# A change to a kernel

A Trainium2 kernel in Tile. Each change is traced through the code before it is run; then its result is given, and at the end why.

## The inputs

The reference program's inputs, by name, type and shape:

~~~text
L0_attn_u: float32 [2, 1024, 1024]
L0_attn_Lambda_ri: float32 [64, 2]
L0_attn_p_ri: float32 [64, 2]
L0_attn_q_ri: float32 [64, 2]
L0_attn_Vc_ri: float32 [64, 64, 2]
L0_attn_Ct_ri: float32 [1, 64, 2]
L0_attn_Bp: float32 [64, 1]
L0_attn_D: float32 [1]
L0_attn_log_step: float32 [1]
L0_ffn_gate_qweight: int32 [128, 2752]
L0_ffn_gate_scales: float32 [8, 2752]
L0_ffn_gate_qzeros: int32 [8, 344]
L0_ffn_gate_g_idx: int32 [1024]
L0_ffn_up_qweight: int32 [128, 2752]
L0_ffn_up_scales: float32 [8, 2752]
L0_ffn_up_qzeros: int32 [8, 344]
L0_ffn_up_g_idx: int32 [1024]
L0_ffn_down_qweight: int32 [344, 1024]
L0_ffn_down_scales: float32 [21, 1024]
L0_ffn_down_qzeros: int32 [21, 128]
L0_ffn_down_g_idx: int32 [2752]
~~~

## The kernel

This version passes the check below. Parts that the changes do not touch are left out, as marked.

~~~python
import math
from contextlib import ExitStack
import concourse.bass as bass
import concourse.tile as tile
from concourse import mybir
from concourse.masks import make_identity
from concourse._compat import with_exitstack
F32 = mybir.dt.float32
BF16 = mybir.dt.bfloat16
F16 = mybir.dt.float16
I32 = mybir.dt.int32
I8 = mybir.dt.int8
U8 = mybir.dt.uint8
U16 = mybir.dt.uint16
F32R = mybir.dt.float32r
AF = mybir.ActivationFunctionType
ALU = mybir.AluOpType
AX = mybir.AxisListType
ET = mybir.EngineType
PSUM = bass.MemoryType.PSUM
DRAM = bass.MemoryType.DRAM
P = 128
HID = 1024
INTER = 2752
TOK = 2048
TB = 512
NT = TB // P
NC = HID // P
NF = (INTER + P - 1) // P
GK = 8
GD = 21
TW = 6
WIDE = INTER // P
HALF = INTER - WIDE * P
WAVES = [list(range(3 * w, 3 * w + 3)) for w in range(5)] + [[15, 16], [17, 18], [19, 20]]
STEPS = [(w, g) for w in range(len(WAVES)) for g in range(GK)]
NH = HID // 512
EIGHT = 8.0
LIFT = 2.0**20
NST = 64
EPS = 1e-5
# ... lines 42 to 44 left out
ROUND = 12582912.0
def width(f):
    return min(P, INTER - f * P)
# ... lines 48 to 79 left out
):
# ... lines 81 to 83 left out
    const = ctx.enter_context(tc.tile_pool(name="const", bufs=1))
    small = ctx.enter_context(tc.tile_pool(name="small", bufs=2))
    xpool = ctx.enter_context(tc.tile_pool(name="x", bufs=10))
    xtpool = ctx.enter_context(tc.tile_pool(name="xT", bufs=1))
    hpool = ctx.enter_context(tc.tile_pool(name="h", bufs=2 * NF))
    wpool = ctx.enter_context(tc.tile_pool(name="w", bufs=5))
    bpool = ctx.enter_context(tc.tile_pool(name="bytes", bufs=6))
    qpool = ctx.enter_context(tc.tile_pool(name="q", bufs=4))
    gpool = ctx.enter_context(tc.tile_pool(name="g", bufs=3))
    hfpool = ctx.enter_context(tc.tile_pool(name="hf", bufs=3))
    ypool = ctx.enter_context(tc.tile_pool(name="y", bufs=4))
    ppool = ctx.enter_context(tc.tile_pool(name="ps", bufs=1, space=PSUM))
    dpool = ctx.enter_context(tc.tile_pool(name="dram", bufs=1, space=DRAM))
    turn_of = list(range(8))
    held = {}
    def bank(name, hold=False):
        i = next(i for i in turn_of if i not in held.values())
        turn_of.remove(i)
        turn_of.append(i)
        tile_ = ppool.tile([P, 512], F32, tag=f"bank{i}", name=name)
        if hold:
            held[id(tile_)] = i
        return tile_
    def acc(name):
        return bank(name, hold=True)
    def give_back(*tiles):
        for tile_ in tiles:
            i = held.pop(id(tile_))
            turn_of.remove(i)
            turn_of.append(i)
    def t4(name):
        return xpool.tile([P, HID], F32, tag="x", name=name)
    def t2(name, dt=F32):
        return hpool.tile([P, 512], dt, tag="h", name=name)
    ident = const.tile([P, P], F32, tag="ident", name="ident")
    make_identity(nc, ident)
    row_t = const.tile([P, 1], F32, tag="row", name="row_t")
    shift_t = const.tile([P, 1], I32, tag="shift", name="shift_t")
    def in_order_of_writing(f, *engines):
# ... lines 123 to 125 left out
        for e in engines:
            last = next((i for i in reversed(written[:start]) if i.engine == e), None)
            for ins in written[start:]:
                if ins.engine == e:
                    if last is not None:
                        tc.add_manual_dep(
# ... lines 132 to 140 left out
    x = {}
    ln = {}
    def load_x(b, src):
        x[b] = []
        for t in range(NT):
            xt = t4(f"x_{b}_{t}")
            nc.sync.dma_start(xt, src[t])
            x[b].append(xt)
    def rows_of(dram, b):
        return [dram[bass.ds(b * TB + t * P, P), :] for t in range(NT)]
    def moments(b, k):
        for _ in moments_by_tile(b, k):
            pass
    def moments_by_tile(b, k):
        name = f"{b}_{k}"
        stats = small.tile([P, NT, 2, 6], F32, tag="stats", name=f"stats_{name}")
        mv = small.tile([P, NT, 2], F32, tag="mv", name=f"mv_{name}")
        for t in range(NT):
            for i in range(2):
                nc.vector.bn_stats(stats[:, t, i, :], x[b][t][:, bass.ts(i, 512)])
            nc.vector.bn_aggr(mv[:, t, :], stats[:, t, :, :].rearrange("p a s -> p (a s)"))
            yield
        guess(b, k, mv)
    def guess(b, k, mv):
        name = f"{b}_{k}"
        ve = small.tile([P, NT], F32, tag="ve", name=f"ve_{name}")
        nc.vector.tensor_scalar(ve, mv[:, :, 1], EPS, None, ALU.add)
        r = small.tile([P, NT], F32, tag="r", name=f"r_{name}")
        half = small.tile([P, NT], I32, tag="half", name=f"half_{name}")
        nc.vector.tensor_scalar(half, ve.bitcast(I32), 1, None, ALU.logical_shift_right)
        nc.vector.tensor_scalar(
            r.bitcast(I32), half, -1.0, float(0x5F3759DF), ALU.mult, ALU.add
        )
        ln[b] = (mv, ve, r)
    def deviations(b, k, factor=1.0):
        mv, ve, r = ln.pop(b)
        e = small.tile([P, NT], F32, tag="e", name=f"e_{b}_{k}")
        for three in (3.0, 12.0, 768.0):
            nc.vector.tensor_tensor(e, r, r, ALU.mult)
            nc.vector.tensor_tensor(e, e, ve, ALU.mult)
            nc.vector.scalar_tensor_tensor(r, e, three, r, ALU.subtract, ALU.mult)
        nc.vector.tensor_scalar(r, r, -factor / 8192, None, ALU.mult)
        for t in range(NT):
            ln[b, t] = (mv[:, t, 0:1], r[:, t : t + 1], k)
        return r
    def normalized(b, t):
        m, r, k = ln[b, t]
        n = t4(f"xn_{b}_{k}_{t}")
        nc.vector.tensor_scalar(n, x[b][t], m, r, ALU.subtract, ALU.mult)
        return n
    def turned(n, name):
        ps = bank(name)
        for k in range(4):
            nc.tensor.transpose(ps[:, bass.ts(k, P)], n[:, bass.ts(k, P)], ident)
        return ps.rearrange("p (c t) -> p c t", c=4)
    pieces = {}
    def turn(b, t, n, half, by_pool=False):
        k = ln[b, t][2]
        if b not in pieces:
            pieces[b] = [
                xtpool.tile([P, NC, TB], dt, tag=f"xT{w}", name=f"xT{w}_{b}_{k}")
                for w, dt in (("h", F32R), ("l", F16))
            ]
        hi, lo = (a[:, 4 * half : 4 * half + 4, bass.ts(t, P)] for a in pieces[b])
        ps = turned(n, f"pt_{b}_{k}_{t}_{half}")
        if by_pool:
            both = gpool.tile([P, TB], F32, tag="g", name=f"turn_{b}_{k}_{t}_{half}")
            both = both.rearrange("p (c t) -> p c t", c=4)
            nc.scalar.copy(both, ps)
            nc.gpsimd.tensor_copy(hi, both)
            nc.gpsimd.tensor_tensor(lo, both, hi.bitcast(F32), ALU.subtract)
        else:
            nc.scalar.copy(hi, ps)
            nc.vector.tensor_tensor(lo, ps, hi.bitcast(F32), ALU.subtract)
    UNITS = 2 * WIDE + 1
    rat = const.tile([P, UNITS, GK], F32, tag="rat", name="rat")
    ratd = const.tile([P, NC, GD], F32, tag="ratd", name="ratd")
    s_gu = const.tile([P, UNITS, GK], F32, tag="s_gu", name="s_gu")
    s_dn = const.tile([P, NC, GD], F32, tag="s_dn", name="s_dn")
    z_dram = dpool.tile([2 * GK, INTER], I32, tag="z", name="z_dram")
    zd_dram = dpool.tile([GD, HID], I32, tag="zd", name="zd_dram")
    ok = const.tile([P, 8], F32, tag="ok", name="ok")
    flag = const.tile([1, 1], I32, tag="flag", name="flag")
    SEG = 8
    SEGD = 4
    def zero_words(which):
        if which:
            n = HID // 8 // SEGD
            z = t2("zq_1").bitcast(I32)[: GD * SEGD, :n]
            nc.sync.dma_start(z, down_qz.rearrange("g (s n) -> (g s) n", s=SEGD))
            return z
        n = INTER // 8 // SEG
        z = t2("zq_0").bitcast(I32)[:, :n]
        for i, src in enumerate((gate_qz, up_qz)):
            own = slice(GK * SEG * i, GK * SEG * (i + 1))
            nc.scalar.dma_start(z[own], src.rearrange("g (s n) -> (g s) n", s=SEG))
        return z
    def unpacked_zeros(tab, z, zi):
        p, n = z.shape
        for k in range(8):
            nc.vector.tensor_scalar(
                zi.rearrange("p (a k) -> p k a", k=8)[:, k, :],
                z,
                4 * k,
                15,
                ALU.logical_shift_right,
                ALU.bitwise_and,
            )
        nc.vector.tensor_scalar(
            tab.bitcast(U16).rearrange("p (n k) -> p n k", k=2),
            zi.unsqueeze(2).to_broadcast([p, 8 * n, 2]),
            -8.0 * 257,
            120.0 * 257,
            ALU.mult,
            ALU.add,
        )
    def zero_points(which, z):
        p, n = z.shape
        zi, tab = (t2(f"{a}_{which}").bitcast(I32)[:p, : 8 * n] for a in ("zi", "ztab"))
        unpacked_zeros(tab, z, zi)
        dst, seg = (zd_dram, SEGD) if which else (z_dram, SEG)
        nc.sync.dma_start(dst.rearrange("g (s n) -> (g s) n", s=seg), tab)
    def inverse(inv, s, name):
        sq = t2(f"sq_{name}")[:, : s.shape[1]]
        nc.vector.tensor_tensor(sq, s, s, ALU.mult)
        nc.vector.scalar_tensor_tensor(inv, sq, 2.0**-60, s, ALU.is_lt, ALU.add)
        nc.vector.reciprocal(inv, inv)
    def scale_rows(k0, k1, queue=nc.sync):
        n = k1 - k0
        row = t4(f"srow_{k0}") if n > 4 else t2(f"srow_{k0}")
        for m, src in enumerate((gate_s, up_s)):
            queue.dma_start(row[m * GK : (m + 1) * GK, : n * P], src[:, k0 * P : k1 * P])
        if k1 < WIDE:
            return row, None
        half = t2("srow_half")
        for m, src in enumerate((gate_s, up_s)):
            queue.dma_start(half[:GK, m * HALF : (m + 1) * HALF], src[:, WIDE * P :])
        return row, half
    def scales(k0, k1, rows):
        n = k1 - k0
        row, half = rows
        ps = bank(f"ps_s{k0}")
        u0, u1 = 2 * k0, 2 * k1
# ... lines 284 to 287 left out
        if k1 == WIDE:
            nc.tensor.transpose(ps[:, bass.ts(2 * n, GK)], half[:GK, :P], ident[:GK, :GK])
            u1 = UNITS
        s = s_gu[:, u0:u1]
# ... lines 292 to 294 left out
        inverse(inv, flat(s), k0)
        own = rat[:, u0:u1]
        inv = inv.rearrange("p (u g) -> p u g", g=GK)
        nc.vector.tensor_tensor(own[:, :, : GK - 1], s[:, :, : GK - 1], inv[:, :, 1:], ALU.mult)
        nc.vector.tensor_scalar(
            own[:, :, GK - 1 :], s[:, :, GK - 1 :], 1.0 / (EIGHT * LIFT), None, ALU.mult
        )
    def scales_down():
        ps = bank("ps_d")
        for i in range(2):
            row = t2(f"drow_{i}")
            nc.sync.dma_start(row[:GD], down_s[:, bass.ts(i, 512)])
            for k in range(4):
                nc.tensor.transpose(
                    ps[:, bass.ts(4 * i + k, GD)], row[:GD, bass.ts(k, P)], ident[:GD, :GD]
                )
        n = NC * GD
        flat = s_dn.rearrange("p c g -> p (c g)")
        nc.vector.tensor_copy(flat, ps[:, :n])
        inv = t2("inv_d")[:, :n]
        inverse(inv, flat, "d")
        inv = inv.rearrange("p (c g) -> p c g", c=NC)
        nc.vector.tensor_tensor(
            ratd[:, :, : GD - 1], s_dn[:, :, : GD - 1], inv[:, :, 1:], ALU.mult
# ... lines 319 to 322 left out
    def in_range(s, col):
        n = s.shape[1]
        sq = t2(f"rs_{col}")[:, :n]
        nc.vector.tensor_tensor(sq, s, s, ALU.mult)
        for k, (op, lim) in enumerate(((ALU.is_ge, 2.0**-60), (ALU.is_le, 2.0**60))):
            t = t2(f"rg_{col}_{k}")[:, :n]
            nc.vector.tensor_scalar(t, sq, lim, None, op)
            nc.vector.tensor_reduce(ok[:, col + k : col + k + 1], t, AX.X, ALU.min)
    def in_order():
        nc.gpsimd.memset(ok, 1.0)
        in_range(s_gu.rearrange("p u g -> p (u g)"), 0)
        in_range(s_dn.rearrange("p c g -> p (c g)"), 2)
        ix = t4("ix")
        for dst, src, o in ((row_t, c_row, HID - 2), (shift_t.bitcast(F32), c_shift.bitcast(F32), HID - 1)):
            nc.sync.dma_start(ix[:, o : o + 1], src)
            nc.gpsimd.tensor_copy(dst, ix[:, o : o + 1])
# ... lines 339 to 344 left out
        nc.sync.dma_start(raw[full : full + 1, 2, : INTER - full * P], down_idx[full * P :].unsqueeze(0))
        f = t4("ixf")[:32, : 3 * P].rearrange("p (i k) -> p i k", i=3)
        nc.vector.tensor_copy(f, raw)
        nc.vector.tensor_scalar(f, f, float(GD - 1), None, ALU.min)
        want = small.tile([32, 1], F32, tag="want", name="want")
# ... lines 350 to 355 left out
        all_ok = small.tile([P, 1], F32, tag="all_ok", name="all_ok")
        nc.vector.tensor_reduce(all_ok, ok[:, 0:6], AX.X, ALU.min)
        ps = bank("ps_ok")
        nc.tensor.matmul(ps[:1, :1], all_ok, ok[:, 6:7], start=True, stop=True)
        nc.vector.tensor_scalar(flag, ps[:1, :1], P - 0.5, None, ALU.is_lt)
    def units(w):
        got = [2 * f + i for i in range(2) for f in WAVES[w]]
        return got + [2 * WIDE] * (w == len(WAVES) - 1)
    width_of = lambda w: len(units(w)) * P
    w_q = [
        dpool.tile([HID, width_of(w)], I8, tag=f"wq{w}", name=f"wq{w}") for w in range(len(WAVES))
    ]
    wd_q = [dpool.tile([INTER, 512], I8, tag=f"wdq{a}", name=f"wdq{a}") for a in range(NH)]
    def columns(w):
        f0, f1 = WAVES[w][0], WAVES[w][-1] + 1
        got = [(i, f0 * P, f1 * P) for i in range(2)]
        if w == len(WAVES) - 1:
            got += [(i, WIDE * P, INTER) for i in range(2)]
        o = 0
        for i, lo, hi in got:
            yield slice(o, o + hi - lo), i, lo, hi
            o += hi - lo
    first_tile = bpool.tile([P, width_of(0)], I8, tag="b", name="b_0_0")
    minus_128 = const.tile([P, 1], F32, tag="minus_128", name="minus_128")
    packed = {}
    NIBBLES = 0x78787878
    def fetch(w, queues=(nc.sync, nc.sync)):
        raw = t4(f"raw_{w}").bitcast(I32)[:, : width_of(w)]
        for own, i, lo, hi in columns(w):
            queues[i].dma_start(raw[:, own], (gate_qw, up_qw)[i][:, lo:hi])
        packed[w] = [raw, None]
    def fetch_zeros(w):
        z = t4(f"z_{w}").bitcast(I32)[:, : width_of(w)]
        for own, i, lo, hi in columns(w):
            src = z_dram[GK * i : GK * i + GK, lo:hi]
            nc.sync.dma_start(z[:, own], src.unsqueeze(1).to_broadcast([GK, 16, hi - lo]))
        packed[w][1] = z
    def first_zero_words():
        n = width_of(0) // 8
        z = t2("zq_first").bitcast(I32)[:, :n]
        for queue, (own, i, lo, hi) in zip((nc.sync, nc.scalar), columns(0)):
            own = slice(own.start // 8, own.stop // 8)
            src = (gate_qz, up_qz)[i][:, lo // 8 : hi // 8]
            wide = src.unsqueeze(1).to_broadcast([GK, 16, own.stop - own.start])
            queue.dma_start(z[:, own], wide)
        return z
    def first_split(zq):
        n = width_of(0)
        z, zi, even = (t4(f"{a}_w0").bitcast(I32)[:, :n] for a in ("z", "zi", "even"))
        raw = packed.pop(0)[0]
        unpacked_zeros(z, zq, zi)
# ... lines 407 to 411 left out
        nc.vector.tensor_scalar(both, both, 0x8080, None, ALU.bitwise_xor)
        def rest():
            upper = even.bitcast(U16).rearrange("p (n k) -> p n k", k=2)[:, :, 1]
            nc.vector.tensor_scalar(upper, upper, 0x8080, None, ALU.bitwise_xor)
        def dequantize(j):
            q = t2(f"q_0_{j}").bitcast(I8)[:, :n]
            view = lambda a, dt: a.bitcast(dt).rearrange("p (n k) -> p k n", k=4)[:, j // 2, :]
            if j in (0, 2):
                nc.scalar.activation(q, view(even, U8), AF.Identity, bias=minus_128)
            else:
                nc.gpsimd.tensor_copy(q, view(raw if j % 2 else even, I8))
            nc.sync.dma_start(first_tile[j:P:8], q[: P // 8])
            queue = nc.sync if j in (0, 2) else nc.gpsimd
            queue.dma_start(w_q[0].rearrange("(r j) n -> j r n", j=8)[j], q)
        return rest, dequantize
    def signed_bytes(key, raw, even, z):
        view = lambda a: a.bitcast(I8).rearrange("p (n k) -> p k n", k=4)
        packed[key] = view(even), view(raw)
        shifts = (3, ALU.logical_shift_left), (1, ALU.logical_shift_right)
        for part, (n, shift) in zip((even, raw), shifts):
            both = part.bitcast(U16)
            nc.vector.tensor_scalar(part, raw, n, NIBBLES, shift, ALU.bitwise_and)
            yield
            nc.vector.tensor_tensor(both, both, z.bitcast(U16), ALU.add)
            yield
            nc.vector.tensor_scalar(both, both, 0x8080, None, ALU.bitwise_xor)
            yield
    def split(w):
        raw, z = packed[w]
        even = t4(f"even_{w}").bitcast(I32)[:, : width_of(w)]
        return signed_bytes(w, raw, even, z)
    def in_pieces(at, hooks_and_steps, pieces):
        held = {}
        def piece(last):
            def step():
                if not held:
                    held[0] = pieces()
                for _ in held[0]:
                    if not last:
                        break
            in_order_of_writing(step, ET.DVE)
# ... lines 453 to 455 left out
    def dequantize(w, j):
        q = qpool.tile([P, width_of(w)], I8, tag="q", name=f"q_{w}_{j}")
        nc.gpsimd.tensor_copy(q, packed[w][j % 2][:, j // 2, :])
        nc.sync.dma_start(w_q[w].rearrange("(r j) n -> j r n", j=8)[j], q)
        if j == 7:
            packed.pop(w)
    def fetch_down(a, rt):
        n = min(P, INTER // 8 - rt * P)
        cs = bass.ts(a, 512)
        both = t4(f"rawd_{a}_{rt}").bitcast(I32)[:n].rearrange("p (i n) -> p i n", i=2)
        nc.sync.dma_start(both[:, 0], down_qw[rt * P : rt * P + n, cs])
        z = t4(f"zd_{a}_{rt}").bitcast(I32)[:n, :512]
        g0 = 8 * rt
        full = min(8, GD - g0)
        src = zd_dram[g0 : g0 + full, cs]
        nc.sync.dma_start(z[: 16 * full], src.unsqueeze(1).to_broadcast([full, 16, 512]))
        if n > 16 * full:
            rest = n - 16 * full
            nc.sync.dma_start(z[16 * full :], zd_dram[GD - 1 : GD, cs].to_broadcast([rest, 512]))
        packed[a, rt] = (both, z)
    def split_down(a, rt):
        both, z = packed[a, rt]
        return signed_bytes((a, rt), both[:, 0], both[:, 1], z)
    def dequantize_down(a, rt, j):
        src = packed[a, rt][j % 2][:, j // 2, :]
        n = src.shape[0]
        q = qpool.tile([P, 512], I8, tag="q", name=f"qd_{a}_{rt}_{j}")[:n]
        nc.gpsimd.tensor_copy(q, src)
        rows = wd_q[a][8 * P * rt : 8 * P * rt + 8 * n]
        nc.sync.dma_start(rows.rearrange("(r j) n -> j r n", j=8)[j], q)
        if j == 7:
            packed.pop((a, rt))
    def first_weights(up, dn, at):
        for w in range(1, len(WAVES)):
            s0 = (0, 3, 8 * w - 15)[min(w, 3) - 1]
            steps = (0, 1, 2, 2, 3, 3) if w == 1 else range(6)
            in_pieces(at, [(up, s0 + d) for d in steps], lambda w=w: split(w))
            copies = {1: (2, 2, 3, 3, 3, 3, 3, 3), 2: (3, 3, 4, 4, 6, 6, 7, 7)}
# ... lines 494 to 498 left out
        s0 = len(STEPS) - 12
        when = lambda n: (up, s0 + n) if n < 12 else (dn, (5 * (n - 12)) // 6)
        for n in range(6 * 8):
            k, j = divmod(n, 8)
# ... lines 503 to 508 left out
    LOAD, MAKE = 4, 3
    queue = []
    for j in range(TOK // TB * 2):
        queue += [(j, "up", s) for s in range(len(STEPS))]
        queue += [(j, "down", d) for d in range(NH * NF)]
    loaded, made = {}, {}
    def load_bytes(i):
# ... lines 516 to 519 left out
        if stage == "up":
            w, g = STEPS[s]
            loaded[i] = t = bpool.tile([P, width_of(w)], I8, tag="b", name=f"b_{j}_{s}")
# ... lines 523 to 525 left out
        loaded[i] = t = bpool.tile([P, 512], I8, tag="b", name=f"bd_{j}_{s}")
# ... lines 527 to 529 left out
    def make_weights(i):
        j, stage, s = queue[i]
        b = loaded.pop(i)
        made[i] = t = wpool.tile(list(b.shape), F32R, tag="w", name=f"w_{stage}_{j}_{s}")
        if j == 0 and stage == "up" and s > 2 and s % GK in (1, 2, 5):
            nc.scalar.copy(t, b)
        else:
            nc.gpsimd.tensor_copy(t, b)
    at_use = [0]
    def next_weights():
        i = at_use[0]
        at_use[0] += 1
        for k in range(LOAD) if i == 0 else ():
            load_bytes(k)
        for k in range(MAKE) if i == 0 else ():
            make_weights(k)
        if i + LOAD < len(queue):
            load_bytes(i + LOAD)
        if i + MAKE < len(queue):
            make_weights(i + MAKE)
        return made.pop(i)
    h = {}
    def scaled(on_act, dst, src, sc):
        if on_act:
            nc.scalar.activation(dst, src, AF.Copy, scale=sc)
        else:
            nc.vector.tensor_tensor(dst, src, sc.to_broadcast([P, TB]), ALU.mult)
    def gate_up(j, b, hooks):
        hi, lo = pieces[b]
        ps = {}
        for s, (wi, g) in enumerate(STEPS):
# ... lines 561 to 603 left out
    def gated(j, f, pg, pu):
        g = gpool.tile([P, TB], F32, tag="g", name=f"g_{j}_{f}")
        nc.scalar.activation(g, pg, AF.Silu, scale=rat[:, 2 * f, GK - 1 :])
        hf = hfpool.tile([P, TB], F32, tag="hf", name=f"hf_{j}_{f}")
        last = rat[:, 2 * f + 1, GK - 1 :]
        nc.vector.scalar_tensor_tensor(hf, pu, last, g, ALU.mult, ALU.mult)
        hi = hpool.tile([P, TB], F32R, tag="h", name=f"hh_{j}_{f}")
        nc.gpsimd.tensor_copy(hi, hf)
        lo = hpool.tile([P, TB], F32R, tag="h", name=f"hl_{j}_{f}")
        nc.gpsimd.tensor_tensor(lo, hf, hi.bitcast(F32), ALU.subtract)
        h[f] = (hi, lo)
    def gated_half(j, p):
        last = rat[:, 2 * WIDE, GK - 1 :]
        low, high = slice(0, HALF), slice(HALF, P)
        g = gpool.tile([P, TB], F32, tag="g", name=f"g_{j}_half")
        nc.scalar.activation(g[high], p[low], AF.Silu, scale=last[low])
        hf = hfpool.tile([P, TB], F32, tag="hf", name=f"hf_{j}_half")
        nc.vector.scalar_tensor_tensor(hf[high], p[high], last[high], g[high], ALU.mult, ALU.mult)
        both = hpool.tile([P, TB], F32R, tag="h", name=f"hb_{j}")
        nc.vector.tensor_copy(both[high], hf[high])
        nc.vector.tensor_tensor(both[low], hf[high], both[high].bitcast(F32), ALU.subtract)
        h[WIDE] = (both,)
    yT = {}
    def down(j, b, hooks):
        steps = [(a, f) for a in range(NH) for f in range(NF)]
        for d, (a, f) in enumerate(steps):
# ... lines 630 to 634 left out
            for c in range(4):
# ... lines 636 to 647 left out
                elif f == NF - 1:
                    y = ypool.tile([P, TB], F32, tag="y", name=f"y_{j}_{a}_{c}")
# ... lines 650 to 653 left out
    def back(b, a, t):
        ps = bank(f"pb_{b}_{a}_{t}")
        for c in range(4):
            nc.tensor.transpose(ps[:, bass.ts(c, P)], yT[a, c][:, bass.ts(t, P)], ident)
        part = x[b][t][:, bass.ts(a, 512)]
        nc.vector.tensor_tensor(part, part, ps, ALU.add)
    near = const.tile([P, 4, P], F32, tag="near", name="near")
    after = const.tile([P, 4, P], F32, tag="after", name="after")
    ahead = const.tile([P, 4, P], F32, tag="ahead", name="ahead")
    middle = const.tile([P, 2, P], F32, tag="middle", name="middle")
    k_dram = dpool.tile([1, P - 1 + HID], F32, tag="k", name="k_dram")
    s4 = {}
    def s4_poles():
        vc = t4("s4_vc").rearrange("p (c m) -> p c m", c=8)
        free = vc[:, 4:8, :].rearrange("p c m -> p (c m)")
        used = [0]
        def tiny(n=1, dt=F32):
            used[0] += n
            return free[:, used[0] - n : used[0]].bitcast(dt)
# ... lines 673 to 714 left out
        halves = [slice(0, 512), slice(512, HID)]
        for own in halves:
# ... lines 717 to 722 left out
        for own in halves:
# ... lines 724 to 733 left out
        for own in halves:
# ... lines 735 to 771 left out
        def tiny(n):
            used[0] += n
            return work[:, used[0] - n : used[0]]
        half = tiny(2 * NC).rearrange("p (i c) -> p i c", i=2)
# ... lines 776 to 789 left out
        sums = tiny(8 * NC).rearrange("p (c k) -> p c k", k=8)
# ... lines 791 to 794 left out
        def op(o, l, r, f):
            if o not in tmp:
                tmp[o] = tiny(NC)
            nc.gpsimd.tensor_tensor(tmp[o], l, r, f)
            return tmp[o]
        mul, add, sub = ALU.mult, ALU.add, ALU.subtract
# ... lines 801 to 837 left out
        rest = t2("s4_rest")
# ... lines 839 to 863 left out
    def s4_toeplitz():
# ... lines 865 to 891 left out
        for dst, d in ((after, 3), (ahead, 1)):
            yield
            own = dst[:, 0:3]
            nc.gpsimd.tensor_tensor(own, blocks[:, d : d + 5 : 2], blocks[:, 2:7:2], ALU.subtract)
            yield
            nc.gpsimd.tensor_tensor(dst[:, 3], dst[:, 2], dst[:, 1], ALU.subtract)
            nc.gpsimd.tensor_tensor(dst[:, 2], dst[:, 0], dst[:, 1], ALU.subtract)
        for i in range(2):
            src = blocks[:, 2 + 4 * i]
            nc.gpsimd.tensor_tensor(middle[:, i], src, blocks[:, 4], ALU.subtract)
    def s4_tables():
        yield from s4_poles()
        yield
        yield from s4_roots()
        yield
        yield from s4_response()
        yield
        yield from s4_toeplitz()
    S4_PIECES = 63
    def convolve(b, t, s, name):
        sums = ypool.tile([P, TB], F32, tag="y", name=f"sums_{name}")
        sums = sums.rearrange("p (c t) -> p c t", c=4)
        quad = ypool.tile([P, TB], F32, tag="y", name=f"quad_{name}")
        quad = quad[:, : 2 * P].rearrange("p (c t) -> p c t", c=2)
        nc.gpsimd.tensor_tensor(sums[:, 0:3], s[:, 0:6:2, :], s[:, 1:6:2, :], ALU.add)
        nc.gpsimd.tensor_tensor(quad, s[:, 0:2, :], s[:, 2:4, :], ALU.add)
        nc.gpsimd.tensor_tensor(sums[:, 3], sums[:, 0], sums[:, 1], ALU.add)
        def product(dst, lhsT, rhs, start=False, stop=False):
            nc.tensor.matmul(dst, lhsT, rhs, start=start, stop=stop, skip_group_check=True)
        for o in range(2):
            if o:
                yield
            own = bank(f"pc_{name}_{o}")
            flat = own.rearrange("p (d m) -> p d m", d=4)
            mine = s[:, 4 * o : 4 * o + 4]
            product(flat[:, 0:2], mine[:, 0], near[:, 0:2], start=True)
            product(flat[:, 1], mine[:, 1], near[:, 0])
            product(flat[:, 2:4], mine[:, 2], near[:, 0:2])
            product(flat[:, 3], mine[:, 3], near[:, 0])
            product(flat[:, 3], mine[:, 0], after[:, 0])
            product(flat[:, 2], mine[:, 1], ahead[:, 0], stop=(o == 0))
            both = bank(f"pb_{name}_{o}")
            if o == 0:
                product(both[:, :P], sums[:, 0], near[:, 2], start=True, stop=True)
            else:
                for y in range(2):
                    product(flat[:, 2 * y + 1], s[:, 2 - 2 * y], after[:, 2 + y])
                    product(flat[:, 2 * y], s[:, 3 - 2 * y], ahead[:, 2 + y], stop=(y == 1))
                twice = both.rearrange("p (y m) -> p y m", y=4)
                product(twice[:, 0], sums[:, 1], middle[:, 0], start=True)
                product(twice[:, 1], sums[:, 0], middle[:, 1])
                product(twice[:, 1], sums[:, 2], near[:, 2])
                for y in range(2):
                    product(twice[:, y], sums[:, 3], near[:, 3])
                product(twice[:, 3], quad[:, 0], after[:, 1])
                product(twice[:, 2], quad[:, 1], ahead[:, 1], stop=True)
            part = x[b][t][:, bass.ts(o, 512)]
            nc.vector.tensor_tensor(part, part, own, ALU.add)
            part = part.rearrange("p (y h m) -> p y h m", y=2, h=2)
            if o == 0:
                part = part[:, 1]
                add = both[:, :P].unsqueeze(1).to_broadcast([P, 2, P])
                nc.vector.tensor_tensor(part, part, add, ALU.add)
            else:
                add = twice[:, 0:2].unsqueeze(2).to_broadcast([P, 2, 2, P])
                nc.vector.tensor_tensor(part, part, add, ALU.add)
                add = twice[:, 2:4].unsqueeze(1).to_broadcast([P, 2, 2, P])
                nc.vector.tensor_tensor(part, part, add, ALU.add)
    def turn_whole(n, name):
        s = t4(name).rearrange("p (c t) -> p c t", c=NC)
        for half in range(2):
            ps = turned(n[:, bass.ts(half, 512)], f"{name}_{half}")
            dst = s[:, 4 * half : 4 * half + 4, :]
            if half:
                nc.vector.tensor_copy(dst, ps)
            else:
                nc.scalar.copy(dst, ps)
        return s
    def general():
        w_f = [
            dpool.tile([P, 2, NC, width(f)], F32, tag=f"wf{f}", name=f"wf{f}") for f in range(NF)
        ]
        wd_f = [dpool.tile([width(f), HID], F32, tag=f"wdf{f}", name=f"wdf{f}") for f in range(NF)]
        def one_hot(dst, idx_dram, n, groups, packed, name):
            raw = t4(f"ix_{name}")
            i = raw[:, :n].bitcast(I32)
            nc.sync.dma_start(i, idx_dram.partition_broadcast(P))
            f = t4(f"if_{name}")[:, :n]
            nc.vector.tensor_copy(f, i)
            neg = raw[:, :n]
# ... lines 982 to 984 left out
            if packed:
                f = f.rearrange("p (r j) -> p j r", j=NC)
                dst = dst.rearrange("p (j r) -> p j r", j=NC)
            nc.vector.tensor_scalar(dst, f, row_t, None, ALU.is_equal)
        def gather_table(dst, s_dram, z_dram, groups, n, name):
            s = t4(f"s_{name}")[:, :n]
            nc.gpsimd.memset(s, 0.0)
            for k in range(3):
# ... lines 993 to 1003 left out
            for k in range(1, 3):
                for lo in range(k, 3):
                    rows = slice(32 * lo, 32 * lo + 32)
                    nc.vector.tensor_tensor(s[rows, :], s[rows, :], dst[rows, :], ALU.subtract)
                    nc.vector.tensor_copy(dst[rows, :], s[rows, :])
        def table(s_dram, z_dram, groups, n, name):
            tab = t2(f"tab_{name}").bitcast(BF16)
            gather_table(tab[:, :n], s_dram, z_dram, groups, n, name)
            return tab
        def weights(part, lhsT_of, rhs_of, n, parts, name):
            view = lambda ps: ps[: part.shape[0], : n * parts]
            for what, rows, op in (("z", slice(96, P), ALU.subtract), ("s", slice(0, 96), ALU.mult)):
                ps = bank(f"p{what}_{name}")
                for k in range(parts):
                    lhsT = lhsT_of(k)[rows]
                    nc.tensor.matmul(
                        ps[: lhsT.shape[1], k * n : (k + 1) * n],
                        lhsT,
                        rhs_of(k)[rows],
                        start=True,
                        stop=True,
                    )
                src = part.bitcast(I32) if what == "z" else part
                nc.vector.tensor_tensor(part, src, view(ps), op)
        oh = []
        for i, ix in enumerate((gate_idx, up_idx)):
            o = t2(f"oh_{i}").bitcast(BF16)
            one_hot(o, ix, HID, GK, True, f"{i}")
            oh.append(o)
        for f in range(NF):
            m = width(f)
# ... lines 1035 to 1042 left out
            for i, src in enumerate((gate_qw, up_qw)):
                qw = t2(f"qw_{f}_{i}").bitcast(I32)[:, :m]
                nc.sync.dma_start(qw, src[:, f * P : f * P + m])
                for a in range(2):
# ... lines 1047 to 1066 left out
                    )
        table_d = table(down_s, down_qz, GD, HID, "d")
        ohd = []
        for c0 in range(0, INTER, HID):
            n = min(HID, INTER - c0)
            o = t2(f"ohd_{c0}").bitcast(BF16)
            one_hot(o[:, :n], down_idx[c0 : c0 + n], n, GD, False, f"d{c0}")
            ohd.append(o)
        for f in range(NF):
            m = width(f)
            wd = t4(f"wd1_{f}")
            wi = wd.bitcast(I32)[:m]
            for k in range(8):
# ... lines 1080 to 1083 left out
            for nh in range(2):
                weights(
                    wd[:m, bass.ts(nh, 512)],
                    lambda k: ohd[f // NC][:, bass.ts(f % NC, P)][:, :m],
                    lambda k: table_d[:, bass.ts(nh, 512)],
                    512,
# ... lines 1090 to 1093 left out
        def packed_rows(n, t, xt, name):
            for half in range(2):
                ps = bank(f"{name}_{t}_{half}")
                for k in range(4):
                    src = n.rearrange("p (r j) -> p j r", j=NC)[:, 4 * half + k, :]
                    nc.tensor.transpose(ps[:, bass.ts(k, P)], src, ident)
                for k in range(4):
                    nc.vector.tensor_copy(xt[4 * half + k][:, bass.ts(t, P)], ps[:, bass.ts(k, P)])
        def feed_forward(b, k):
            moments(b, k)
            deviations(b, k)
            xt = [t2(f"xt_{b}_{k}_{c}") for c in range(NC)]
            for t in range(NT):
                packed_rows(normalized(b, t), t, xt, f"pp_{b}_{k}")
            hs = []
            for f in range(NF):
                m = width(f)
                got = []
                for i in range(2):
                    ps = bank(f"pf_{b}_{k}_{f}_{i}")
                    for a in range(2):
# ... lines 1115 to 1117 left out
                        for j in range(4):
                            c = 4 * a + j
                            nc.tensor.matmul(
                                ps[:m], w[:, j, :], xt[c], start=(c == 0), stop=(c == NC - 1)
                            )
                    got.append(ps)
                g = gpool.tile([P, TB], F32, tag="g", name=f"gf_{b}_{k}_{f}")
                nc.scalar.activation(g[:m], got[0][:m], AF.Silu)
                hf = t2(f"hf_{b}_{k}_{f}")
                nc.vector.tensor_tensor(hf[:m], g[:m], got[1][:m], ALU.mult)
                hs.append(hf)
            for t0 in range(0, NT, 2):
                ps = {(t, nh): bank(f"pd_{b}_{k}_{t}_{nh}") for t in (t0, t0 + 1) for nh in range(2)}
                for f in range(NF):
                    m = width(f)
                    wd = t4(f"wdl_{b}_{k}_{t0}_{f}")
                    nc.sync.dma_start(wd[:m], wd_f[f])
                    for (t, nh), p in ps.items():
# ... lines 1136 to 1145 left out
        for _ in s4_tables():
            pass
        for b in range(TOK // TB):
            load_x(b, rows_of(u, b))
            feed_forward(b, 1)
            moments(b, 2)
            deviations(b, 2)
            for t in range(NT):
                s = turn_whole(normalized(b, t), f"gt_{b}_{t}")
                for _ in convolve(b, t, s, f"g{b}_{t}"):
# ... lines 1156 to 1160 left out
    x_dram = [dpool.tile([P, HID], F32, tag=f"xs{t}", name=f"xs{t}") for t in range(TOK // P)]
    saved = lambda b: x_dram[b * NT : (b + 1) * NT]
    JOBS = [(0, 1), (1, 1), (0, 3), (1, 3), (2, 1), (3, 1), (2, 3), (3, 3)]
    def fast():
        for j, (b, k) in enumerate(JOBS):
            prev = JOBS[j - 1] if j else None
            after = JOBS[j + 1] if j + 1 < len(JOBS) else None
            up, dn = {}, {}
            def at(hooks, s, f):
                hooks.setdefault(s, []).append(f)
            if prev:
                pb, pk = prev
                for t in range(NT):
                    at(up, t, lambda t=t: back(pb, 1, t))
                if pk == 1:
                    late = 34 if j == 1 else 0
                    at(up, 4, lambda: moments(pb, 2))
                    at(up, 5, lambda: deviations(pb, 2))
                    s4x, s4n = {}, {}
                    def norm(t):
                        s4n[t] = normalized(pb, t)
                    def swap(t):
                        s4x[t] = turn_whole(s4n.pop(t), f"st_{pb}_{t}")
                    parts = {}
                    def conv(t):
                        parts[t] = convolve(pb, t, s4x.pop(t), f"{pb}_{t}")
                        next(parts[t])
                    for t in range(NT):
                        at(up, late + 8 + 4 * t, lambda t=t: norm(t))
                        at(up, late + 10 + 4 * t, lambda t=t: swap(t))
                        at(up, late + 12 + 4 * t, lambda t=t: conv(t))
                        at(up, late + 13 + 4 * t, lambda t=t: next(parts[t], None))
                    at(up, late + 27, lambda: moments(pb, 3))
                    at(up, late + 28, lambda: deviations(pb, 3, LIFT))
                    def save():
                        for t, dst in enumerate(saved(pb)):
                            nc.sync.dma_start(dst, x[pb][t])
                    at(up, late + 28, save)
                else:
                    def store():
                        for t, dst in enumerate(rows_of(out, pb)):
                            nc.sync.dma_start(dst, x[pb][t])
                        x.pop(pb)
                    at(up, 4, store)
            if j == 0:
                rows = {3: srow_next}
                for first_use, s, k0, k1 in ((5, 0, 3, 9), (14, 6, 9, 15), (30, 11, 15, WIDE)):
                    if k0 > 3:
                        load = lambda k0=k0, k1=k1: rows.update({k0: scale_rows(k0, k1)})
                        at(up, s, lambda load=load: in_order_of_writing(load, ET.SP))
                    at(up, first_use, lambda k0=k0, k1=k1: scales(k0, k1, rows.pop(k0)))
                at(up, 40, scales_down)
                zeros = lambda: zero_points(1, zeros_down)
                at(up, 12, lambda: in_order_of_writing(zeros, ET.DVE, ET.SP))
                for c in range(2, NC):
                    more = lambda c=c: rows_by_chunk(c)
                    at(up, c - 2, lambda more=more: in_order_of_writing(more, *STARTING))
                first_weights(up, dn, at)
            if j == 1:
                tables = s4_tables()
                for i in range(S4_PIECES):
                    piece = lambda: in_order_of_writing(lambda: next(tables, None), ET.DVE)
                    at(up, 1 + 42 * i // S4_PIECES, piece)
            if j == 2:
                at(up, 30, in_order)
            if after:
                ab, ak = after
                if ak == 1:
                    at(up, 55 if j == 0 else 6, lambda: load_x(ab, rows_of(u, ab)))
                    if j == 0:
                        steps = [(dn, d) for d in range(3, 8)]
                        in_pieces(at, steps, lambda: moments_by_tile(ab, 1))
                        newton = lambda: deviations(ab, 1, LIFT)
                        at(dn, 8, lambda: in_order_of_writing(newton, ET.DVE))
                    else:
                        both = lambda: moments(ab, 1)
                        at(up, 44, lambda: in_order_of_writing(both, ET.DVE))
                        at(up, 45, lambda: deviations(ab, 1, LIFT))
                an = {}
                pool = j == 0
                def anorm(t):
                    an[t] = normalized(ab, t)
                o = 9 if j == 0 else 0
                for t in range(NT):
                    at(dn, o + 1 + 4 * t, lambda t=t: anorm(t))
                    at(dn, o + 2 + 4 * t, lambda t=t: turn(ab, t, an[t][:, :512], 0, by_pool=pool))
                    at(dn, o + 4 + 4 * t, lambda t=t: turn(ab, t, an[t][:, 512:], 1, by_pool=pool))
            o, gap = (27, 3) if j == 0 else (21, 4)
            at(dn, o, lambda: load_x(b, rows_of(u, b) if k == 1 else saved(b)))
            for t in range(NT):
                at(dn, o + 5 + gap * t, lambda t=t: back(b, 0, t))
            gate_up(j, b, up)
            down(j, b, dn)
        b = JOBS[-1][0]
        for t, dst in enumerate(rows_of(out, b)):
            back(b, 1, t)
            nc.sync.dma_start(dst, x[b][t])
    STARTING = ET.Activation, ET.DVE, ET.SP
    first = {}
    def first_moments(between):
        stats = small.tile([P, NT, 2, 6], F32, tag="stats", name="stats_0_1")
        mv = small.tile([P, NT, 2], F32, tag="mv", name="mv_0_1")
        scratch = t4("scratch")
        squares = small.tile([P, 2], F32, tag="squares", name="squares")
        for i, t in enumerate((1, 3)):
            mean = mv[:, t, 0:1]
            nc.scalar.activation(scratch, x[0][t], AF.Copy, scale=1.0 / HID, accum_out=mean)
            nc.scalar.activation(
                scratch, x[0][t], AF.Square, bias=mean, scale=-1.0, accum_out=squares[:, i : i + 1]
            )
        for t in (0, 2):
            for i in range(2):
                nc.vector.bn_stats(stats[:, t, i, :], x[0][t][:, bass.ts(i, 512)])
            nc.vector.bn_aggr(mv[:, t, :], stats[:, t, :, :].rearrange("p a s -> p (a s)"))
            between[t]()
        nc.vector.tensor_scalar(mv[:, 1:4:2, 1], squares, 1.0 / HID, None, ALU.mult)
        guess(0, 1, mv)
        return mv, scratch
    def first_rows(t, lo, hi):
        half = lo // 512
        if lo % 512 == 0:
            first[t, half] = t2(f"xn_0_1_{t}_{half}")
        n = first[t, half][:, lo - 512 * half : hi - 512 * half]
        m, r, _ = ln[0, t]
        src = first["x"][t][:, lo:hi]
        if t % 2 or half:
            nc.scalar.activation(n, src, AF.Identity, bias=first["bias"][:, t : t + 1], scale=r)
        else:
            nc.vector.tensor_scalar(n, src, m, r, ALU.subtract, ALU.mult)
    def first_turn(c):
        if c == 0:
            pieces[0] = [
                xtpool.tile([P, NC, TB], dt, tag=f"xT{w}", name=f"xT{w}_0_1")
                for w, dt in (("h", F32R), ("l", F16))
            ]
        hi, lo = (a[:, c, :] for a in pieces[0])
        ps = bank(f"pt_0_1_{c}")
        for t in range(NT):
            src = first[t, c // 4][:, bass.ts(c % 4, P)]
            nc.tensor.transpose(ps[:, bass.ts(t, P)], src, ident)
        if c < 5:
            nc.scalar.copy(hi, ps)
            nc.vector.tensor_tensor(lo, ps, hi.bitcast(F32), ALU.subtract)
        else:
            both = gpool.tile([P, TB], F32, tag="g", name=f"turn_0_1_{c}")
            nc.scalar.copy(both, ps)
            nc.gpsimd.tensor_copy(hi, both)
            nc.gpsimd.tensor_tensor(lo, both, hi.bitcast(F32), ALU.subtract)
    def rows_by_chunk(c):
        if c < 4:
            first_rows(2 * c - 4, 512, HID)
        first_turn(c)
    def keep_warm(n, src=None):
        ps = bank("warm")
        for k in range(n):
            nc.tensor.transpose(ps[:, :P], ident if src is None else src[:, :P], ident)
    def start():
        zq = first_zero_words()
        first["x"] = x[0] = [t4(f"x_0_{t}") for t in range(NT)]
        fetch(0, (nc.sync, nc.scalar))
        for t, src in enumerate(rows_of(u, 0)):
            (nc.sync, nc.scalar)[t % 2].dma_start(x[0][t], src)
        nc.gpsimd.memset(minus_128, -128.0)
        warm = small.tile([P, 1], F32, tag="warm", name="warm")
# ... lines 1325 to 1327 left out
        zeros_down = zero_words(1)
        rest, dequantize_first = first_split(zq)
        for j in (1, 3, 5, 7):
            dequantize_first(j)
        mv, scratch = first_moments({0: rest, 2: lambda: None})
        for j in (4, 6, 0, 2):
            dequantize_first(j)
# ... lines 1335 to 1337 left out
        bias = small.tile([P, NT], F32, tag="bias", name="bias")
        r = deviations(0, 1, LIFT)
        nc.vector.scalar_tensor_tensor(bias, mv[:, :, 0], -1.0, r, ALU.mult, ALU.mult)
        first["bias"] = bias
        for t in range(NT):
            first_rows(t, 0, P)
        zero_points(0, zeros)
# ... lines 1345 to 1352 left out
        for t in (1, 3):
            first_rows(t, 512, HID)
        fetch_zeros(1)
        fetch(2)
# ... lines 1357 to 1365 left out
_INS = [
# ... lines 1367 to 1388 left out
_OUTS = [((2, 1024, 1024), "float32")]
def _constants():
    import numpy as _np
    L = HID
    k = _np.arange(L)
    a = _np.pi * k / L
    rows = _np.stack([_np.sin(a), _np.cos(a)])
    half = _np.stack([_np.cos(a), _np.sin(a)]).reshape(2, NC, P).transpose(2, 0, 1)
    turn = 2 * _np.pi * ((_np.arange(P)[:, None] * k[None, :]) % L) / L
    dft = _np.stack([_np.cos(turn), _np.sin(turn)], axis=1)
# ... lines 1399 to 1404 left out
    return {
        "c_rows": f(rows),
        "c_half": f(half),
        "c_dft": f(dft),
        "c_eight": f(eight),
# ... lines 1410 to 1412 left out
def kernel(**inputs):
# ... lines 1414 to 1422 left out
    for name, a in given.items():
        arrays[f"in_{name}_dram"] = a
        args.append(
            nc.dram_tensor(
                f"in_{name}_dram", a.shape, _mybir.dt.from_np(a.dtype), kind="ExternalInput"
            ).ap()
        )
    for i, (shape, dtype) in enumerate(_OUTS):
        dt = _mybir.dt.from_np(_np.dtype(dtype))
        args.append(nc.dram_tensor(f"out_{i}_dram", shape, dt, kind="ExternalOutput").ap())
    with _tile.TileContext(nc) as tc:
# ... lines 1434 to 1438 left out
~~~

## The check

Each version is built for the chip and then run in the instruction-level simulator with its race detector on. The run must end, and the outputs must be finite and agree with the reference within bounds. A version can fail by a data race, a semaphore race, a deadlock, NaN or inf, wrong values, a read of memory that it has not written, or a refusal by the build. The simulator fills memory that was never written with NaN and refuses most reads of bytes that still belong to an earlier tile. Tile gives a tile its slot at its first write; tiles of one tag take their slots in the order in which the code first writes them, while other ready work may be reordered; a deadlock over slots is found when the kernel is built.

## Change 1, to the kernel above

~~~diff
--- before.py
+++ after.py
@@ -212,6 +212,45 @@
         else:
             nc.scalar.copy(hi, ps)
             nc.vector.tensor_tensor(lo, ps, hi.bitcast(F32), ALU.subtract)
+    def turn_by_dma(b, t, after):
+        k = ln[b, t][2]
+        name = f"{b}_{k}_{t}"
+        if b not in pieces:
+            pieces[b] = [
+                xtpool.tile([P, NC, TB], dt, tag=f"xT{w}", name=f"xT{w}_{b}_{k}")
+                for w, dt in (("h", F32R), ("l", F16))
+            ]
+        hi_t, lo_t = (a[:, :, bass.ts(t, P)] for a in pieces[b])
+        halves = [slice(0, 512), slice(512, HID)]
+        m, r, _ = ln[b, t]
+        n = t4(f"xn_{name}")
+        for own in halves:
+            nc.vector.tensor_scalar(n[:, own], x[b][t][:, own], m, r, ALU.subtract, ALU.mult)
+        yield
+        hi = t4(f"hi_{name}").bitcast(F32R)
+        top = hfpool.tile([P, HID], BF16, tag="hf", name=f"top_{name}")
+        mid = hfpool.tile([P, HID], BF16, tag="hf", name=f"mid_{name}")
+        lo = gpool.tile([P, HID], F16, tag="g", name=f"lo_{name}")
+        for own in halves:
+            nc.gpsimd.tensor_copy(hi[:, own], n[:, own])
+            nc.gpsimd.tensor_copy(top[:, own], n[:, own])
+            yield
+            nc.gpsimd.tensor_tensor(mid[:, own], hi[:, own].bitcast(F32), top[:, own], ALU.subtract)
+            yield
+            nc.gpsimd.tensor_tensor(lo[:, own], n[:, own], hi[:, own].bitcast(F32), ALU.subtract)
+            yield
+        both = t4(f"turned_{name}").bitcast(BF16).rearrange("p (i c t) -> p i c t", i=2, c=NC)
+        def transposes():
+            nc.sync.dma_start(both[:, 0], top, transpose=True)
+            nc.sync.dma_start(both[:, 1], mid, transpose=True)
+            nc.sync.dma_start(lo_t, lo, transpose=True)
+        transposes()
+        def sums():
+            for half in range(2):
+                own = slice(4 * half, 4 * half + 4)
+                nc.gpsimd.tensor_tensor(hi_t[:, own], both[:, 0, own], both[:, 1, own], ALU.add)
+                yield
+        after.append(sums())
     UNITS = 2 * WIDE + 1
     rat = const.tile([P, UNITS, GK], F32, tag="rat", name="rat")
     ratd = const.tile([P, NC, GD], F32, tag="ratd", name="ratd")
@@ -1241,7 +1280,17 @@
                 def anorm(t):
                     an[t] = normalized(ab, t)
                 o = 9 if j == 0 else 0
-                for t in range(NT):
+                turns = {}
+                def turning(t):
+                    if t not in turns:
+                        turns[t] = [], []
+                        turns[t] += (turn_by_dma(ab, t, turns[t][1]),)
+                    rest = turns[t][1] or turns[t][2:]
+                    next(rest[0], None)
+                for t in range(NT if j else 0):
+                    for d in (0, 1, 2, 3, 4, 5, 6, 8, 10, 11):
+                        at(dn, 1 + 9 * t + d, lambda t=t: turning(t))
+                for t in range(0 if j else NT):
                     at(dn, o + 1 + 4 * t, lambda t=t: anorm(t))
                     at(dn, o + 2 + 4 * t, lambda t=t: turn(ab, t, an[t][:, :512], 0, by_pool=pool))
                     at(dn, o + 4 + 4 * t, lambda t=t: turn(ab, t, an[t][:, 512:], 1, by_pool=pool))
~~~

### Trace

1. The diff, hunk by hunk.
 - Hunk 1 adds the generator `turn_by_dma(b, t, after)`. It touches tags "xTh"/"xTl" (`pieces`), three tiles of tag "x" (`n`, `hi`, `turned`), two of "hf" (`top`, `mid`, BF16 [128,1024]) and one of "g" (`lo`, F16 [128,1024]). It adds DVE normalisation, Pool splits, three transposing DMAs on `nc.sync` and a Pool sum. It uses no PSUM bank and no explicit semaphore.
 - Hunk 2 adds `turns` and `turning`. For `j > 0` it hooks ten `dn` steps per t, and the old PE turns stay only for `j == 0`.

2. Does the bookkeeping call the generators properly? `turns[t] = [], []` makes a pair, and `turns[t] += (turn_by_dma(...),)` makes a triple that keeps the same second list. `rest = turns[t][1] or turns[t][2:]` gives `(gen,)` while the list is empty, then `[sums]`.
 - Call 1 writes `n`.
 - Calls 2, 3, 4 do half 0: `hi`/`top`, `mid`, `lo`. Calls 5, 6, 7 do half 1.
 - Call 8 runs past the last yield, issues `transposes()`, appends `sums()` and ends, with `next(..., None)` absorbing the end.
 - Calls 9 and 10 do the two halves of `sums`.
 The offsets `(0, 1, 2, 3, 4, 5, 6, 8, 10, 11)` are ten, so the work is complete.

3. Do the hooks fall inside the down stage? `steps` in `down` has NH*NF = 2*22 = 44 entries, 0 to 43. For t=0 the steps are 1..12, t=1 10..21, t=2 19..30, t=3 28..39. The last, 1+27+11 = 39, is below 44. The loop of `down` that calls the hooks is left out; the passing hooks reach `o + 5 + gap * t` = 38 for j > 0 and the j == 0 turns reach 9+4+12 = 25. Step 39 is an ordinary `(a=1, f=17)` trip. Closures over `ab` and `turns` run in the same `j` iteration, through `down(j, b, dn)`.

4. Is the source still the right data at step 28? `n(3)` reads `x[ab][3]`. At step 21 `load_x(b, ...)` replaces `x[b]`, not `x[ab]`, and adjacent jobs always differ in b: (0,1),(1,1),(0,3),(1,3),(2,1),(3,1),(2,3),(3,3). Each k=3 successor's values come from `deviations(pb, 3, LIFT)` at up `late + 28` = 62 at most, below 64. For k=1 successors they come at up 45. `ln[ab, t]` exists in both cases.

5. Sizes under existing tags. "hf" and "g" held [128,512] F32, 2048 bytes per partition; [128,1024] BF16 or F16 is also 2048. "x" is 4096: `both` bitcast to BF16 gives 2048 elements, and 2*8*128 = 2048. No pool grows.

6. Can tag "x", with 10 slots, lock up? Around step 11 of j=1: `x[0][0]` ended its life with `n(0)`, so three `x[ab]` tiles remain, or two once `n(1)` has been written at step 10. With `turned(0)`, `n(1)` and `hi(1)` the count is at most 6.
 At step 21, after `n(2)` at 19, `x[ab][3]`, `n(2)`, `hi(2)` and four reloaded tiles make 7. `turned(1)` finished its `sums` at step 20 and 21; counted anyway, it makes 8.
 At step 29, four `x[b]`, `turned(2)`, `n(3)`, `hi(3)` make 7. At step 37 `turned(3)` follows the last reads of `n(3)` and `hi(3)`.
 The old `x[b]` copy was last read by its own turn in the preceding job, or its save. The count stays under 10 in program order, so no first write needs a later release.

7. Tags "hf" and "g", 3 slots each. `top(t)`, `mid(t)` are consumed by the transposes at step 9+9t. `top(t+1)` is written at 11+9t and `mid(t+1)` at 12+9t. The third slot takes `top(1)`; `mid(1)` takes a slot freed by transposes already issued. `lo` is one per t. The next users are `gated` tiles in the following gate_up, after all these reads in code order. The sync queue waits only on Pool work that stands earlier in the code, so no cycle forms there.

8. The single-slot "xT" tiles. `pieces[b]` is created when absent; the line that removes an old entry is left out, and this test matches the one in `turn`. The current job's gate_up has read the old tile before `down` begins, so the slot wait points backwards. The lo tile is first written by DMA at step 9 and the hi tile by Pool at step 11, both after gate_up.

9. Are all bytes of the new pieces written? `hi_t[:, 0:4]` and `hi_t[:, 4:8]` come from `sums`, for each t. `lo_t` covers all eight chunks of columns ts(t,128). Four t fill 512 columns. Before that, `n`, `hi`, `top`, `mid`, `lo` are each written in both `own` halves, and `both[:, 0]`, `both[:, 1]` are full outputs of the first two transposes. Nothing is read unwritten.

10. Does the layout agree? The old path puts input column c*128+p, token t at partition p, chunk c. The transposes take a [128 tokens, 1024] source and a destination [128, 8, 128]. Transposed row c*128+p lands at partition p, block c if the builder reads the destination as the natural blocked form. The Trainium skill does not say how a three-dimensional destination is taken. This stays a residual risk.

11. Transpose legality. The DMA page of the Trainium skill requires HWDGE, an SBUF destination, a 2-byte dtype, a partition count in multiples of 16 and 32-byte alignment. The queue is `nc.sync`, dtypes are BF16, BF16, F16, and there are 128 partitions. `lo_t` starts at t*256 bytes, and chunks step 1024 bytes. Source and destination dtypes agree, so no cast is asked. The same page warns of corruption between two transposing streams; here all three are on SP, a single stream, and no other issuer transposes.

12. Does splitting hi into two BF16 pieces lose value? `hi` is n rounded to float32r. `top` keeps 8 significant bits of n and `mid` 8 bits of the remainder, so the pair covers about 16 bits. The F16 `lo` correction in the passing code presumes a `hi` much shorter than fp32. If float32r keeps 16 significant bits or fewer, `top + mid` restores hi exactly, and `lo = n - hi` complements it. With normalized values near 2**20, a residue of relative size 2**-12 is near 2**8, well inside F16. Even a `mid` rounding would leave an error near 2**-17 relative.

13. Operand legality of the Pool work. All inputs and outputs are in SBUF: `hi`, `n`, `top`, `mid`, `lo`, `both`, `hi_t`. GpSimd touches no PSUM. The final `tensor_tensor` writes F32R, so the matmul operand is still produced under that dtype. No reduction is involved, so there is no low-precision accumulation.

14. Ordering. The DMA reads of `top`, `mid`, `lo` follow Pool writes; the `sums` read follows DMA writes; gate_up reads follow both. All are tile accesses whose waits Tile generates. The Pool-to-Pool pair `top` then `mid` goes through the same tracking, and each core owns the same partitions in both instructions.

15. Forecast: the counts, slots, coverage and arithmetic close. The riskiest new access is `nc.sync.dma_start(lo_t, lo, transpose=True)` with its strided three-dimensional destination; its dtype, alignment and queue meet the stated constraints, and `lo_t, lo_` shapes hold the same 1024 values per partition. A refusal or another block order there would be the first way to fail; passing is the more likely result.

Verdict before the run: it passes the check (chance of passing: 72 in 100).

### Result

The version passed the check. It also gave the right result on a Trainium2 chip.

## Why change 1 passed

A near version read memory that it had not written, or went out of bounds:

~~~text
RuntimeError: Attempt to read data for sbuf tensor xTh_0_3_5243 (id: 825) accessed memory that's potentially conflicting with
  - xTh_1_1_2568 (line 201, id: 454)
~~~

From that version to this one:

~~~diff
--- before.py
+++ after.py
@@ -245,5 +245,4 @@
             nc.sync.dma_start(both[:, 1], mid, transpose=True)
             nc.sync.dma_start(lo_t, lo, transpose=True)
-        yield
         transposes()
         def sums():
~~~

The easiest place to break is the match between two hand-kept counts. `for d in (0, 1, 2, 3, 4, 5, 6, 8, 10, 11)` grants ten calls of `turning` per t. The generator needs ten: one for `n`, six for the two halves, one that falls through to `transposes()` and `after.append(sums())`, and two for `sums`. The last call runs `half` = 1, which writes `hi_t[:, 4:8]`. The next gate_up can then read a whole `xTh` tile.

The near version had one more `yield` before `transposes()`. Call 8 stopped there, call 9 issued the DMAs and appended `sums()`, and call 10 wrote only `hi_t[:, 0:4]`. Nothing called an eleventh time, so chunks 4 to 7 of every t stayed unwritten. The tag has one slot (`bufs=1`), so those bytes still belonged to the previous tile.

The message fits: at `j` = 1, `JOBS` goes from (1, 1) to (0, 3), and the read of `xTh_0_3_5243` met `xTh_1_1_2568`. It does not name the reader, likely a gate_up matmul. The rule comes from the code: the granted calls must reach the last write of both generators, because nothing reports a generator left suspended at a `yield`. The stated check refuses the stale read. The near version on a chip: not run.

The trace in hindsight. The forecast was right. Steps 2 and 9 decided it: ten calls against ten offsets, and both halves of `hi_t` written. Step 6 is false in "At step 37 `turned(3)`": 1+27+8 = 36, as step 7's own 9+9t gives; the slot count is unaffected. Step 7 is false in "waits only on Pool work": the first `lo_t` DMA also waits for the earlier `xTl` tile in its single slot, as step 8 implies.

Step 10's doubt over the three-dimensional destination is settled by the pass and the correct chip result. Step 8 rests partly on left-out gate_up lines, and step 12 guesses the width of float32r; the accepted values show the split accurate enough here.

To carry over. When work is cut into a generator driven from a fixed list of hooks with `next(..., None)`, count the calls needed to reach its last write and that of any generator it appends, and compare with the hooks granted: one extra `yield` silently drops the last write.
